# A change to a kernel

A Trainium2 kernel in raw Bass. Each change is traced through the code before it is run; then its result is given, and at the end why.

## The inputs

From the reference program:

~~~python
kernel_name = 'mk_gnn_resnorm_d4_gnn_r64_809bf7'
~~~

The reference program's inputs, by name, type and shape:

~~~text
x: float32 [100000, 64]
src: int32 [25000]
dst: int32 [25000]
edge_attr_32: float32 [25000, 32]
node_vec: float32 [100000]
L0_gnn_msg_w1: float32 [160, 64]
L0_gnn_msg_b1: float32 [64]
L0_gnn_msg_w2: float32 [64, 64]
L0_gnn_msg_b2: float32 [64]
L0_gnn_upd_w1: float32 [128, 64]
L0_gnn_upd_b1: float32 [64]
L0_gnn_upd_w2: float32 [64, 64]
L0_gnn_upd_b2: float32 [64]
L0_gnn_ln_g: float32 [64]
L0_gnn_ln_b: float32 [64]
L1_gnn_Wq: float32 [64, 64]
L1_gnn_bq: float32 [64]
L1_gnn_Wk: float32 [64, 64]
L1_gnn_bk: float32 [64]
L1_gnn_Wv: float32 [64, 64]
L1_gnn_bv: float32 [64]
L1_gnn_Wo: float32 [64, 64]
L1_gnn_bo: float32 [64]
L1_gnn_Wf: float32 [64, 64]
L1_gnn_bf: float32 [64]
L1_gnn_gamma: float32 [64]
L1_gnn_beta: float32 [64]
L3_gnn_W0: float32 [64, 64]
L3_gnn_b0: float32 [64]
L3_gnn_W1: float32 [64, 64]
L3_gnn_b1: float32 [64]
L3_gnn_W2: float32 [64, 64]
L3_gnn_b2: float32 [64]
~~~

## The kernel

This version passes the check below. Parts that the changes do not touch are left out, as marked.

~~~python
import concourse.bass as bass
from concourse import mybir
from contextlib import ExitStack
import itertools
F32 = mybir.dt.float32
I32 = mybir.dt.int32
BF16 = mybir.dt.bfloat16
ALU = mybir.AluOpType
ACT = mybir.ActivationFunctionType
AX = mybir.AxisListType
N = 100000
E = 25000
H = 64
ED = 32
# ... lines 15 to 18 left out
SW = 256
SLOTS = P * SW
LOGS = 15
LOGW = 8
IDB = 15
HALF = N // 2
PADKEY = 115000
FAR = float(1 << 20)
SORT_STEPS = 28
CT = 4
# ... lines 29 to 35 stand in the diff
CATC = slice(2, 2 + 2 * H)
RC = W + H
NP = 125
NPP = N // NP
G = NPP // STEPS
DW = G * H
# ... lines 42 to 52 stand in the diff
class Chain:
    def __init__(self, eng, sem, links=0):
        self.eng, self.sem, self.links, self.step, self.n = eng, sem, links, 0, 0
    def start(self, step):
        assert self.n in (0, self.links), (self.n, self.links)
        self.step, self.n = step, 0
    def __call__(self, ins):
        self.n += 1
        ins.then_inc(self.sem, 1)
        self.eng.wait_ge(self.sem, self.step * self.links + self.n)
SCOPES = itertools.count()
# ... lines 64 to 66 left out
    def sem(name):
        used.append(nc.alloc_semaphore(f"{name}_{n}"))
        return used[-1]
# ... lines 70 to 74 left out
    sb = lambda name, shape, dt=F32: ctx.enter_context(nc.sbuf_tensor(f"{name}_{n}", shape, dt))
    ps = lambda name, shape: ctx.enter_context(nc.psum_tensor(f"{name}_{n}", shape, F32))
    return sb, ps, sem
def rows_of(table):
    return table.rearrange("(p n) h -> p (n h)", p=NP)
def halves(table):
    return table.rearrange("n (two h) -> (n two) h", two=2)
def over_tiles(col, width, n):
    return col.unsqueeze(2).to_broadcast([col.shape[0], n, width])
# ... lines 84 to 87 left out
def load_constants(nc, g):
    with ExitStack() as ctx:
        sb, ps, sem = scope(nc, ctx)
        loaded = sem("constants_loaded")
# ... lines 92 to 101 left out
        def _(sp):
            n = [0]
            def load(dst, src):
                n[0] += 16
                sp.dma_start(dst, src).then_inc(loaded, 16)
            load(g["ident"][:, :], a["eye"])
            load(g["w_msg1"][:, :], a["L0_gnn_msg_w1"][0:2 * H, :])
            load(g["w_msg1e"][:, :], a["L0_gnn_msg_w1"][2 * H:2 * H + ED, :])
# ... lines 110 to 129 left out
            sp.wait_ge(loaded, n[0])
class XTables:
    def __init__(self, nc, g, sb, sem, begin, end):
        self.g, self.begin, self.end = g, begin, end
        self.x_in = sb("x_in", [NP, 2, DW])
        self.pair = sb("pair", [NP, 2, G, 2 * W])
        self.blanked, self.copied, self.woke, self.act_woke = sem("pair_blank"), sem("x_copied"), sem("x_load_woke"), sem("x_copy_woke")
        self.loaded = [sem("x_loaded_even"), sem("x_loaded_odd")]
        self.stored = [sem("pair_stored_even"), sem("pair_stored_odd")]
    def steps(self, eng):
        assert (self.end - self.begin) % 2 == 0
        for n in range(2):
            yield self.begin + n, n, n, 0
        with eng.Fori(1, (self.end - self.begin) // 2) as i:
            for b in range(2):
                yield i * 2 + (self.begin + b), i * 2 + b, b, i
    def blank(self, eng):
        pair = self.pair
        eng.memset(pair[:, :, :, 0:2], 0.0)
        eng.memset(pair[:, :, :, AC], 0.0)
        eng.memset(pair[:, :, :, RC:RC + 1], float(ROWS))
        eng.memset(pair[:, :, :, RC + 1:2 * W], 0.0).then_inc(self.blanked, 1)
    def load(self, eng):
        for it, n, b, k in self.steps(eng):
            if not first(n, 2):
                wake(eng, self.copied, n - 1, self.woke)
            eng.dma_start(self.x_in[:, b, :], rows_of(self.g["in"]["x"])[:, bass.ds(it * DW, DW)]).then_inc(self.loaded[b], 16)
    def build(self, act):
        act.wait_ge(self.blanked, 1)
        for it, n, b, k in self.steps(act):
            wake(act, self.loaded[b], (k + 1) * 16, self.act_woke)
            if not first(n, 2):
                wake(act, self.stored[b], k * 16, self.act_woke)
            act.activation(self.pair[:, b, :, XC], tiled(self.x_in[:, b, :], G), ACT.Copy).then_inc(self.copied, 1)
            act.wait_ge(self.copied, n + 1)
            act.dma_start(rows_of(self.g["XA0"])[:, bass.ds(it * (2 * G * W), 2 * G * W)],
# ... lines 166 to 168 left out
def sort_edges(nc, g):
    with ExitStack() as ctx:
        sb, ps, sem = scope(nc, ctx)
# ... lines 172 to 182 left out
        EPP = E // NP
        record = sb("record", [NP, EPP, ED + 1], I32)
        srcs = sb("srcs", [NP, EPP], I32)
# ... lines 186 to 197 left out
        def _(sp):
            sp.wait_ge(s_pad, 1)
            full = E // SW
            for q, name in enumerate(("dst", "src")):
                k = g["in"][name]
                sp.dma_start(keys[0:full, q, :], k[0:full * SW, :].rearrange("(p f) a -> p (f a)", f=SW)).then_inc(s_keys, 16)
                sp.dma_start(keys[full:full + 1, q, 0:E - full * SW],
                             k[full * SW:E, :].rearrange("(p f) a -> p (f a)", p=1)).then_inc(s_keys, 16)
            sp.dma_start(signs[:, :, :], g["in"]["signs"].rearrange("p (k f) -> p k f", k=LOGS)).then_inc(s_const, 16)
            sp.dma_start(record[:, :, 0:ED], g["in"]["edge_attr_32"].bitcast(I32).rearrange("(p e) f -> p e f", p=NP)).then_inc(s_rec, 16)
            sp.dma_start(srcs[:, :], g["in"]["src"].rearrange("(p e) a -> p (e a)", p=NP)).then_inc(s_rec, 16)
# ... lines 209 to 213 left out
            sp.dma_start(g["records"].rearrange("(p e) f -> p (e f)", p=NP), record[:, :, :].rearrange("p e f -> p (e f)")).then_inc(s_recs, 16)
# ... lines 215 to 230 left out
        def _(pool):
# ... lines 232 to 234 left out
            pool.iota(g["slot_row"][:, :].rearrange("p (c t) -> p c t", t=CT), pattern=[[CW, STEPS], [1, CT]], base=0, channel_multiplier=CT)
            pool.wait_ge(s_rec, 32)
            pool.tensor_copy(record[:, :, ED:ED + 1], srcs[:, :].unsqueeze(2)).then_inc(s_joined, 1)
# ... lines 238 to 261 left out
        def _(dve):
            link = Chain(dve, s_dve)
# ... lines 264 to 267 left out
            link(dve.tensor_scalar(tmp2[:, :, :], tmp[:, :, :], HALF, 256 - HALF, ALU.mult, ALU.add))
            link(dve.tensor_tensor(tmp3[:, :, :], keys[:, :, :], tmp2[:, :, :], ALU.add))
# ... lines 270 to 281 left out
            for k in range(1, LOGS + 1):
                s = signs[:, k - 1, :].unsqueeze(1).to_broadcast([P, 2, SW])
                link(dve.tensor_tensor(bufs[1 - at][:, :].rearrange("p (q f) -> p q f", q=2),
                                       bufs[at][:, :].rearrange("p (q f) -> p q f", q=2), s, ALU.mult))
# ... lines 286 to 308 left out
            link(dve.tensor_scalar(tmp2[:, :, :], tmp[:, :, :], -HALF, HALF - 256, ALU.mult, ALU.add))
            link(dve.tensor_scalar(tmp3[:, :, :], w, IDB, 0xFFFF, ALU.logical_shift_right, ALU.bitwise_and))
            link(dve.tensor_tensor(keys[:, :, :], tmp2[:, :, :], tmp3[:, :, :], ALU.add))
            link(dve.tensor_scalar(tmp[:, :, :], w, (1 << IDB) - 1, None, ALU.bitwise_and))
            link(dve.tensor_scalar(flt[:, :, 0, :], tmp[:, :, :], E - 1, None, ALU.min))
# ... lines 314 to 319 left out
            link(dve.scalar_tensor_tensor(flt[:, :, 1, :], same[:, :, :], FAR, keys[:, :, :], ALU.mult, ALU.add))
# ... lines 321 to 326 left out
            dve.tensor_scalar(g["scat_dst_agg"][:, :], g["scat_dst"][:, :], 2.0, 1.0, ALU.mult, ALU.add)
            dve.tensor_scalar(g["dst_x"][:, :], g["dst_id"][:, :], 2.0, None, ALU.mult)
# ... lines 329 to 337 left out
def fetch_records(nc, g):
    with ExitStack() as ctx:
        sb, ps, sem = scope(nc, ctx)
        buf = sb("gathered", [P, 2, CT, ED + 1], I32)
        ix = sb("index", [P, 2, CT], I32)
        tables = XTables(nc, g, sb, sem, SORT_STEPS, STEPS)
        got = [sem("rows_gathered_even"), sem("rows_gathered_odd")]
        ix_ready, w_pool, w_dve, kept = sem("index_staged"), sem("pool_woke"), sem("dve_woke"), sem("rows_kept")
        block = ctx.enter_context(nc.Block())
        @block.gpsimd
        def _(pool):
            for it, b, k in steps(pool):
                if not first(it, 2):
                    wake(pool, kept, it - 1, w_pool)
                stage(pool, ix, b, g["edge_id"], it, ix_ready, w_pool)
                wake(pool, ix_ready, it + 1, w_pool)
                gather_rows(pool, lambda t: buf[:, b, t, :], g["records"], ix, b, got[b])
        @block.vector
        def _(dve):
            tables.blank(dve)
            for it, b, k in steps(dve):
                wake(dve, got[b], (k + 1) * (16 * CT), w_dve)
                dve.tensor_copy(g["record"][:, bass.ds(it * CT, CT), :], buf[:, b, :, :]).then_inc(kept, 1)
        @block.sync
        def _(sp):
            tables.load(sp)
        @block.scalar
        def _(act):
            tables.build(act)
def first(it, n):
    return isinstance(it, int) and it < n
def scatter_steps(pool, gather, scatter):
    for it, b, k in steps(pool, 4):
# ... lines 371 to 377 stand in the diff
        if not first(it, 2):
            sp.wait_ge(used, it - 1)
        sp.dma_start(keep[:, b, :], g["keep"][row, bass.ds(it * CW, CW)].partition_broadcast(parts)).then_inc(loaded[b], 16)
        if dma:
            dma(it, b, k)
def messages(nc, g):
    with ExitStack() as ctx:
        sb, ps, sem = scope(nc, ctx)
        ends = sb("ends", [P, 2, CT, 2, H + 1])
        pair = sb("pair", [P, CT, 2 * H])
        ea = sb("edge_features", [P, 2, CT, ED], I32)
        tile = sb("fill_tile", [NP, 2, DW])
        ix = sb("ix", [P, 3, 2, CT], I32)
        catT = sb("catT", [P, CW])
        eaT = sb("eaT", [ED, CW])
        hT = sb("hT", [H, CW])
        mT = sb("mT", [H, CW])
        keep = sb("keep_row", [H, 2, CW])
        run = sb("running", [H, 2, CW])
        rows = sb("sum_rows", [P, 2, CT, W])
        pT = [ps("pT0", [P, CW]), ps("pT1", [P, CW])]
        pE = ps("pE", [ED, CW])
        pH = ps("pH", [H, CW])
        pM = ps("pM", [H, CW])
        pB = ps("pB", [P, CT * H])
        got = [sem("ends_gathered_even"), sem("ends_gathered_odd")]
        sent = [sem("sums_scattered_even"), sem("sums_scattered_odd")]
        loaded = [sem("keep_loaded_even"), sem("keep_loaded_odd")]
        ix_ready, turned, cat, eat, hid, act_h, msg, act_m = (sem(n) for n in (
# ... lines 407 to 409 left out
        w_pool, w_pe, w_dve = sem("pool_woke"), sem("pe_woke"), sem("dve_woke")
        paired, tiles_ready, filled = sem("ends_paired"), sem("fill_ready"), sem("filled")
        block = ctx.enter_context(nc.Block())
        src_ix = g["record"][:, :, ED:ED + 1]
        @block.gpsimd
        def _(pool):
            def gather(it, b, k):
                if not first(it, 2):
                    wake(pool, paired, it - 1, w_pool)
                    wake(pool, norms, it - 1, w_pool)
                pool.tensor_copy(ix[:, 0, b, :].unsqueeze(2), src_ix[:, bass.ds(it * CT, CT), :]).then_inc(ix_ready, 1)
                pool.tensor_copy(ix[:, 1, b, :], g["dst_id"][:, bass.ds(it * CT, CT)]).then_inc(ix_ready, 1)
                wake(pool, ix_ready, staged(it, 0), w_pool)
                gather_rows(pool, lambda t: ends[:, b, t, 0, :], g["in"]["x_norm"], ix[:, 0], b, got[b])
# ... lines 424 to 430 stand in the diff
                    wake(pool, sent[b], k * (16 * CT), w_pool)
                pool.tensor_copy(ix[:, 2, b, :], g["scat_dst_agg"][:, bass.ds(it * CT, CT)]).then_inc(ix_ready, 1)
                wake(pool, ix_ready, staged(it, 1), w_pool)
                wake(pool, rows_ready, it + 1, w_pool)
# ... lines 435 to 441 stand in the diff
                for n, name in enumerate(("A2", "A3")):
# ... lines 443 to 451 stand in the diff
                wake(pe, paired, it + 1, w_pe)
                wake(pe, ea_ready, it + 1, w_pe)
                for t in range(CT):
                    pe.transpose(pT[b][:, t * P:(t + 1) * P], pair[:, t, :], g["ident"][:, :])
                for t in range(CT):
                    last = pe.transpose(pE[:, t * P:(t + 1) * P], ea[:, b, t, :].bitcast(F32), g["ident"][:, :])
                last.then_inc(turned, 1)
                wake(pe, cat, it + 1, w_pe)
                pe.matmul(pH[:, :], g["w_msg1"][:, :], catT[:, :], start=True, stop=False)
# ... lines 461 to 482 left out
                if not first(it, 1):
                    act.wait_ge(msg, it)
                act.activation(hT[:, :], pH[:, :], ACT.Relu, bias=g["b_msg1"][:, 0:1]).then_inc(act_h, 1)
                act.wait_ge(msg, it + 1)
                if not first(it, 1):
                    act.wait_ge(scanned, it)
                act.activation(mT[:, :], pM[:, :], ACT.Identity, bias=g["b_msg2"][:, 0:1]).then_inc(act_m, 1)
        @block.vector
        def _(dve):
            dve.memset(rows[:, :, :, H:W], 0.0)
            dve.memset(tile[:, 0, :], 0.0)
            dve.tensor_copy(tiled(tile[:, 1, :], G), over_rows(g["r_c2"], NP, G)).then_inc(tiles_ready, 1)
            dve.tensor_scalar(g["src_x"][:, :], g["record"][:, :, ED], 2.0, None, ALU.mult)
            for it, b, k in steps(dve):
                if not first(it, 2):
                    wake(dve, turned, it - 1, w_dve)
                dve.tensor_copy(ea[:, b, :, :], g["record"][:, bass.ds(it * CT, CT), 0:ED]).then_inc(ea_ready, 1)
                wake(dve, got[b], (k + 1) * (16 * 2 * CT), w_dve)
                dve.tensor_copy(g["norm_src"][:, bass.ds(it * CT, CT)], ends[:, b, :, 0, H])
                dve.tensor_copy(g["norm_dst"][:, bass.ds(it * CT, CT)], ends[:, b, :, 1, H]).then_inc(norms, 1)
                wake(dve, turned, it + 1, w_dve)
                if not first(it, 1):
                    wake(dve, hid, it, w_dve)
                dve.tensor_copy(eaT[:, :], pE[:, :]).then_inc(eat, 1)
                wake(dve, act_m, it + 1, w_dve)
                wake(dve, loaded[b], (k + 1) * 16, w_dve)
# ... lines 509 to 512 left out
                dve.tensor_tensor_scan(run[:, b, :], keep[:, b, :], mT[:, :],
                                       0.0 if first(it, 1) else run[:, 1 - b, CW - 1:CW], ALU.mult, ALU.add).then_inc(scanned, 1)
                wake(dve, back, it + 1, w_dve)
                if not first(it, 2):
                    wake(dve, sent[b], k * (16 * CT), w_dve)
                dve.tensor_copy(rows[:, b, :, H], g["slot_row"][:, bass.ds(it * CT, CT)])
                dve.tensor_copy(rows[:, b, :, 0:H], tiled(pB[:, :], CT)).then_inc(rows_ready, 1)
def attention(nc, g):
    with ExitStack() as ctx:
        sb, ps, sem = scope(nc, ctx)
# ... lines 523 to 525 left out
        catT = sb("catT", [P, CW])
        qT = sb("qT", [H, CW])
        prod = sb("prod", [H, CW])
        clip = sb("clip", [P, CW])
        e_low = sb("e_low", [H, CW])
        mz = sb("mz", [P, CW])
        keep = sb("keep_row", [P, 2, CW])
        run = sb("running", [P, 2, CW])
# ... lines 534 to 536 left out
        pT = [ps("pT0", [P, CW]), ps("pT1", [P, CW])]
        pQ, pK, pV = ps("pQ", [H, CW]), ps("pK", [H, CW]), ps("pV", [H, CW])
        pS = ps("pS", [P, CW])
        pB = ps("pB", [P, CT * P])
        got = [sem("ends_gathered_even"), sem("ends_gathered_odd")]
        sent = [sem("sums_scattered_even"), sem("sums_scattered_odd")]
        loaded = [sem("keep_loaded_even"), sem("keep_loaded_odd")]
        ix_ready, turned, cat, qkv, q_ready, prod_ready, score, clipped, exped, weighed = (sem(n) for n in (
            "index_staged", "ends_turned", "cat_copied", "qkv_ready", "q_biased", "prod_ready", "score_summed", "score_clipped",
            "exp_ready", "values_weighed"))
        paired, kept = sem("ends_paired"), sem("src_rows_kept")
        scanned, back, rows_ready, s_dve = (sem(n) for n in ("scanned", "sums_turned_back", "sum_rows_ready", "dve_step"))
        w_pool, w_pe, w_dve = sem("pool_woke"), sem("pe_woke"), sem("dve_woke")
        block = ctx.enter_context(nc.Block())
        @block.gpsimd
# ... lines 552 to 558 stand in the diff
                    wake(pool, paired, it - 1, w_pool)
                    wake(pool, kept, it - 1, w_pool)
                pool.tensor_copy(ix[:, 0, b, :], g["src_x"][:, bass.ds(it * CT, CT)]).then_inc(ix_ready, 1)
                pool.tensor_copy(ix[:, 1, b, :], g["dst_x"][:, bass.ds(it * CT, CT)]).then_inc(ix_ready, 1)
                wake(pool, ix_ready, staged(it, 0), w_pool)
                gather_rows(pool, lambda t: ends[:, b, t, 0, :], halves(g["XA1"]), ix[:, 0], b, got[b])
                gather_rows(pool, lambda t: ends[:, b, t, 1, :], halves(g["XA1"]), ix[:, 1], b, got[b])
            def scatter(it, b, k):
                if not first(it, 2):
                    wake(pool, sent[b], k * (16 * CT), w_pool)
                pool.tensor_copy(ix[:, 2, b, :], g["scat_dst_agg"][:, bass.ds(it * CT, CT)]).then_inc(ix_ready, 1)
                wake(pool, ix_ready, staged(it, 1), w_pool)
                wake(pool, rows_ready, it + 1, w_pool)
# ... lines 572 to 583 stand in the diff
                wake(pe, paired, it + 1, w_pe)
                for t in range(CT):
                    last = pe.transpose(pT[b][:, t * P:(t + 1) * P], pair[:, t, :], g["ident"][:, :])
                last.then_inc(turned, 1)
                wake(pe, cat, it + 1, w_pe)
                if not first(it, 1):
                    wake(pe, weighed, it, w_pe)
                pe.matmul(pQ[:, :], g["wq"][:, :], catT[:, :], start=True, stop=True).then_inc(qkv, 1)
                pe.matmul(pK[:, :], g["wk"][:, :], catT[:, :], start=True, stop=True).then_inc(qkv, 1)
                pe.matmul(pV[:, :], g["wv"][:, :], catT[:, :], start=True, stop=True).then_inc(qkv, 1)
# ... lines 594 to 622 left out
        def _(dve):
            link = Chain(dve, s_dve, 2)
            dve.memset(rows[:, :, :, H:W], 0.0)
            for it, b, k in steps(dve):
# ... lines 627 to 633 left out
                dve.scalar_tensor_tensor(prod[:, :], pK[:, :], g["b_k"][:, 0:1], qT[:, :], ALU.add, ALU.mult).then_inc(prod_ready, 1)
# ... lines 635 to 640 left out
                dve.scalar_tensor_tensor(mz[0:H, :], pV[:, :], g["b_v"][:, 0:1], e_low[:, :], ALU.add, ALU.mult).then_inc(weighed, 1)
                wake(dve, weighed, it + 1, w_dve)
                wake(dve, loaded[b], (k + 1) * 16, w_dve)
# ... lines 644 to 646 left out
                    wake(dve, back, it - 1, w_dve)
                dve.tensor_tensor_scan(run[:, b, :], keep[:, b, :], mz[:, :],
                                       0.0 if first(it, 1) else run[:, 1 - b, CW - 1:CW], ALU.mult, ALU.add).then_inc(scanned, 1)
                wake(dve, back, it + 1, w_dve)
                sums = pB[:, :].rearrange("p (t c) -> p t c", t=CT)
                link(dve.tensor_scalar(z1[:, :, :], sums[:, :, H:P], 1.0, None, ALU.add))
                link(dve.reciprocal(rz[:, :, :], z1[:, :, :]))
                if not first(it, 2):
                    wake(dve, sent[b], k * (16 * CT), w_dve)
# ... lines 656 to 666 stand in the diff
    with ExitStack() as ctx:
        sb, ps, sem = scope(nc, ctx)
        got_rows = sb("got_rows", [P, 2, CT, H])
        scaled = sb("scaled", [P, 2, CT, H])
        ix = sb("ix", [P, 2, 2, CT], I32)
        xT = sb("xT", [H, 2, CW])
        keep = sb("keep_row", [H, 2, CW])
        run = sb("running", [H, 2, CW])
        normed = sb("normed", [P, CT, H])
# ... lines 676 to 678 left out
        pT = [ps("pT0", [H, CW]), ps("pT1", [H, CW])]
        pM = [ps("pM0", [H, CW]), ps("pM1", [H, CW])]
        pB = [ps("pB0", [P, CT * H]), ps("pB1", [P, CT * H])]
        got = [sem("rows_gathered_even"), sem("rows_gathered_odd")]
        sent = [sem("sums_out_even"), sem("sums_out_odd")]
        loaded = [sem("keep_loaded_even"), sem("keep_loaded_odd")]
        ix_ready, turned, copied, prod, scaled_up = (sem(n) for n in ("index_staged", "rows_turned", "turned_copied", "product_ready", "rows_scaled"))
        scanned, back, rows_ready, s_dve = (sem(n) for n in ("scanned", "sums_turned_back", "sum_rows_ready", "dve_step"))
        w_pool, w_pe, w_dve = sem("pool_woke"), sem("pe_woke"), sem("dve_woke")
        lone_ready, lone_sent = sem("lone_row_ready"), sem("lone_row_stored")
        block = ctx.enter_context(nc.Block())
        per_row = 16 * CT if scatter_to is not None else 16
        @block.gpsimd
        def _(pool):
            both = 2 if scatter_to is not None else 1
            def gather(it, b, k):
                if not first(it, 2):
                    wake(pool, scaled_up if weight is not None else turned, it - 1, w_pool)
                pool.tensor_copy(ix[:, 0, b, :], index[:, bass.ds(it * CT, CT)]).then_inc(ix_ready, 1)
                wake(pool, ix_ready, it * 2 - 1 if both == 2 and not first(it, 2) else it + 1, w_pool)
                gather_rows(pool, lambda t: got_rows[:, b, t, :], table, ix[:, 0], b, got[b])
            def scatter(it, b, k):
# ... lines 701 to 713 stand in the diff
        @block.sync
# ... lines 715 to 721 stand in the diff
            def turn(it, b, k):
                if weight is not None:
                    wake(pe, scaled_up, it + 1, w_pe)
                else:
                    wake(pe, got[b], (k + 1) * (16 * CT), w_pe)
                    if not first(it, 2):
                        wake(pe, scanned, it - 1, w_pe)
                for t in range(CT):
                    last = pe.transpose(pT[b][:, t * P:(t + 1) * P], src[:, b, t, :], g["ident"][:, :])
# ... lines 731 to 750 left out
        def _(act):
# ... lines 752 to 756 left out
            def put(it, b, k):
                act.wait_ge(rows_ready, it + 1)
                act.dma_start(rows_to[bass.ds(it * CW, CW), :].rearrange("(p t) h -> p t h", t=CT),
                              rows[:, b, :, :]).then_inc(sent[b], 16)
            if rows_to is not None:
                act.activation(lone[:, :], bias[0:1, :], ACT.Relu).then_inc(lone_ready, 1)
                act.wait_ge(lone_ready, 1)
                act.dma_start(rows_to[ROWS:ROWS + 1, :], lone[:, :]).then_inc(lone_sent, 16)
                act.wait_ge(lone_sent, 16)
            for now in lagged(act):
                if weight is not None and behind(*now, 0):
                    copy(*behind(*now, 0))
                if rows_to is not None and behind(*now, 2):
# ... lines 770 to 776 stand in the diff
                if weight is None:
                    return
                wake(dve, got[b], (k + 1) * (16 * CT), w_dve)
                if not first(it, 2):
                    wake(dve, turned, it - 1, w_dve)
                norm = g["norm_src"][:, bass.ds(it * CT, CT)]
                dve.tensor_tensor(scaled[:, b, :, :], got_rows[:, b, :, :], over_tiles(norm, H, CT), ALU.mult).then_inc(scaled_up, 1)
            def scan(it, b, k):
                wake(dve, prod if weight is not None else turned, it + 1, w_dve)
                wake(dve, loaded[b], (k + 1) * 16, w_dve)
# ... lines 787 to 790 left out
                dve.tensor_tensor_scan(run[:, b, :], keep[:, b, :], (pM if weight is not None else pT)[b][:, :],
                                       0.0 if first(it, 1) else run[:, 1 - b, CW - 1:CW], ALU.mult, ALU.add).then_inc(scanned, 1)
            link = Chain(dve, s_dve, 0 if weight is None else 2 if relu else 1)
            def take_rows(it, b, k):
# ... lines 795 to 797 left out
                if weight is not None:
                    norm = g["norm_dst"][:, bass.ds(it * CT, CT)]
                    link(dve.tensor_tensor(normed[:, :, :], sums, over_tiles(norm, H, CT), ALU.mult))
                    if relu:
                        link(dve.tensor_tensor(biased[:, :, :], normed[:, :, :], over_rows(bias, P, CT), ALU.add))
                if not first(it, 2):
                    wake(dve, sent[b], k * per_row, w_dve)
# ... lines 805 to 808 left out
                else:
                    dve.tensor_tensor(rows[:, b, :, :], normed[:, :, :], over_rows(bias, P, CT), ALU.add).then_inc(rows_ready, 1)
# ... lines 811 to 815 left out
def dense(nc, g, kind, x, agg, out, gather=None):
    mlp, attend = kind == "mlp", kind == "attend"
# ... lines 818 to 820 left out
    update = mlp or attend
    with ExitStack() as ctx:
        sb, ps, sem = scope(nc, ctx)
        xa = sb("xa", [NP, XB, G, 2 * W] if update else [NP, XB, 2, DW])
        z = sb("z", [NP, 2, DW])
        zsq = sb("zsq", [NP, DW])
        yw = 2 * W if mlp else H
        YC = XC if mlp else slice(0, H)
        y = sb("y", [NP, 2, G, yw])
        slot_rows = sb("slot_rows", [NP, XB, G])
        SUM, SQUARES, MEANSQ, NEGHALF, ROOT, TMP, INVERSE, THREE_HALVES = range(8)
        st = sb("stats", [NP, 8, 2, G])
        which = slice(0, 2) if update else slice(1, 2)
        MEAN, RSTD = 0, 1
        pst = ps("pst", [NP, 2, 2, 128])
        load = [sem(f"loaded{n}") for n in range(XB)]
        store = [sem("stored_even"), sem("stored_odd")]
        z_ready, z_squared, z_used, y_ready, s_set, s_dve, s_finish, s_pool, var_ready, root_ready = (sem(n) for n in (
            "z_ready", "z_squared", "z_used", "y_ready", "constants_ready", "dve_step", "dve_finish_step", "pool_step", "variance_ready", "root_ready"))
        w_pe, w_pool, w_dve, w_sp = sem("pe_woke"), sem("pool_woke"), sem("dve_woke"), sem("sp_woke")
        if update:
            hsq = sb("hsq", [NP, DW])
            d = sb("d", [NP, 2, DW])
            xb = sb("xb", [NP, 2, DW])
            u = sb("u", [NP, DW])
# ... lines 846 to 849 left out
            if mlp:
                h = sb("h", [NP, 2, DW])
                hT = [sb(f"hT{q}", [H + 1, QW]) for q in range(2)]
                pH = [ps(f"pH{q}", [H, 512]) for q in range(2)]
                pO = ps("pO", [NP, DW])
                pS = ps("pS", [NP, DW // 2])
                hid, act_h, silu, h_ready = sem("hidden_summed"), sem("hidden_ready"), sem("silu_ready"), sem("h_half_ready")
            else:
                xh = sb("xh", [NP, 2, DW])
                pO = [ps(f"pO{q}", [NP, DW]) for q in range(2)]
                wc = sb("w_centred", [2 * H, H])
                w_mean = sb("w_mean", [2 * H, 1])
                bias = sb("bias_centred", [P, H])
                bias_mean = sb("bias_mean", [P, 1])
                part = sb("bias_part", [P, 3, H], BF16)
                bias3 = sb("bias_parts", [BP[-1] + 1, 8, H], BF16)
# ... lines 866 to 871 stand in the diff
            ix = sb("index", [P, 2, CT], I32)
            got = [sem("fetched_even"), sem("fetched_odd")]
            ix_ready, kept = sem("index_staged"), sem("fetched_kept")
        block = ctx.enter_context(nc.Block())
        gq = G // QN
        LOADS = 16 if update else 32
        def dense_steps(eng):
            for it in range(PEELED):
                yield it, it % 2, it // 2, it % XB, it // XB
            with eng.Fori(0, (STEPS - PEELED) // XB) as i:
                for n in range(PEELED, PEELED + XB):
                    yield i * XB + n, n % 2, i * (XB // 2) + n // 2, n % XB, i + n // XB
        def phases(eng):
            yield from dense_steps(eng)
            for it in (STEPS, STEPS + 1):
                yield it, it % 2, it // 2, it % XB, it // XB
        def tail(it):
            return isinstance(it, int) and it >= STEPS
        @block.sync
        def _(sp):
            for it, b, k, xbuf, xk in dense_steps(sp):
                if not first(it, XB):
                    if update:
                        wake(sp, turned, (it - (XB - 1)) * QN, w_sp)
                        wake(sp, xb_ready, it - (XB - 1), w_sp)
                        if mlp:
# ... lines 898 to 900 left out
                if update:
                    sp.dma_start(xa[:, xbuf, :, :].rearrange("p n h -> p (n h)"), rows_of(x)[:, bass.ds(it * (2 * G * W), 2 * G * W)]).then_inc(load[xbuf], 16)
# ... lines 903 to 905 left out
        if update:
            @block.tensor
            def _(pe):
                def turn(it, xbuf, q):
                    if not (first(it, 1) and q < 2):
                        wake(pe, cat, it * QN + (q - 1), w_pe)
                    for j in range(gq):
                        last = pe.transpose(pT[q % 2][:, j * NP:(j + 1) * NP], xa[:, xbuf, q * gq + j, CATC], g["ident"][0:NP, 0:NP])
# ... lines 914 to 924 left out
                def project(it, b, q):
                    if mlp:
# ... lines 927 to 933 left out
                    for j in range(gq):
                        c = (q * gq + j) * H
                        last = pe.matmul(o[:, c:c + H], left[:, j * NP:(j + 1) * NP], right[:, :], start=mlp, stop=mlp or (q * gq + j) % 8 == 7)
                    last.then_inc(outp, 1)
                pe.wait_ge(s_set, 1)
                for it, b, k, xbuf, xk in dense_steps(pe):
                    if attend:
# ... lines 941 to 944 left out
                    if mlp:
# ... lines 946 to 961 left out
        def _(act):
            def copy(it, q):
                act.wait_ge(turned, it * QN + (q + 1))
                if not (first(it, 1) and q < 2):
                    act.wait_ge(hid if mlp else outp, it * QN + (q - 1))
# ... lines 967 to 977 left out
            def root(it):
                act.wait_ge(var_ready, it + 1)
                act.activation(st[:, ROOT, which, :], st[:, NEGHALF, which, :], ACT.Sqrt, scale=-2.0).then_inc(root_ready, 1)
            def put(it, b):
                act.wait_ge(y_ready, it + 1)
                act.dma_start(rows_of(out)[:, bass.ds(it * (G * yw), G * yw)], y[:, b, :, :].rearrange("p n h -> p (n h)")).then_inc(store[b], 16)
            if mlp:
                act.wait_ge(s_set, 1)
            def squares(it, b):
# ... lines 987 to 991 left out
                if update and not tail(it):
                    if mlp:
# ... lines 994 to 996 left out
                    act.activation(hsq[:, :], h[:, b, :] if mlp else pO[b][:, :], ACT.Square).then_inc(hsqd, 1)
# ... lines 998 to 1000 left out
            for it, b, k, xbuf, xk in phases(act):
                if mlp:
# ... lines 1003 to 1020 left out
                if update and not tail(it):
# ... lines 1022 to 1025 left out
                if update and not tail(it):
# ... lines 1027 to 1033 left out
            if mlp:
                squares(STEPS + 1, 1)
                put(STEPS - 2, 0)
            if not mlp:
                root(STEPS + 1)
            put(STEPS - 1, 1)
            for b in range(2):
                act.wait_ge(store[b], 16 * STEPS // 2)
        @block.gpsimd
        def _(pool):
            link = Chain(pool, s_pool, 12 if mlp else 1 if attend else 0)
            tail_link = Chain(pool, sem("pool_tail_step"))
            def inverse_root(it, link):
                wake(pool, var_ready, it + 1, w_pool)
                r, t = st[:, ROOT, :, :], st[:, TMP, :, :]
                for n in range(3):
                    link(pool.tensor_tensor(t, r, r, ALU.mult))
                    link(pool.tensor_tensor(t, t, st[:, NEGHALF, :, :], ALU.mult))
                    link(pool.tensor_tensor(t, t, st[:, THREE_HALVES, :, :], ALU.add))
                    last = pool.tensor_tensor(r, r, t, ALU.mult)
# ... lines 1054 to 1060 stand in the diff
                    continue
                link.start(it)
                if not update:
                    wake(pool, load[xbuf], (xk + 1) * LOADS, w_pool)
                    if not first(it, 2):
                        wake(pool, z_used, it - 1, w_pool)
                    pool.tensor_tensor(z[:, b, :], xa[:, xbuf, 0, :], xa[:, xbuf, 1, :], ALU.add).then_inc(z_ready, 1)
                    continue
                if mlp:
                    inverse_root(it, link)
                wake(pool, load[xbuf], (xk + 1) * LOADS, w_pool)
                if not first(it, 2):
                    wake(pool, z_ready if mlp else xh_ready, it - 1, w_pool)
                pool.tensor_tensor(tiled(xb[:, b, :], G), xa[:, xbuf, :, XC],
                                   over_rows(g["r_b" if mlp else "r_beta"], NP, G), ALU.add).then_inc(xb_ready, 1)
                wake(pool, d_ready, it + 1, w_pool)
                if not first(it, 1):
                    wake(pool, z_ready, it, w_pool)
                link(pool.tensor_tensor(tiled(u[:, :], G), tiled(d[:, b, :], G),
                                        over_rows(g["r_g" if mlp else "r_gamma"], NP, G), ALU.mult))
                if mlp:
                    wake(pool, xb_ready, it + 1, w_pool)
                else:
                    wake(pool, xh_ready, it + 1, w_pool)
                if not first(it, 2):
                    wake(pool, z_used, it - 1, w_pool)
                pool.tensor_tensor(z[:, b, :], u[:, :], (xb if mlp else xh)[:, b, :], ALU.add).then_inc(z_ready, 1)
                if gather:
                    if not first(it, 2):
                        wake(pool, kept, it - 1, w_pool)
# ... lines 1091 to 1096 stand in the diff
                dve.memset(y[:, :, :, 1:2], 0.0)
                dve.memset(y[:, :, :, W:2 * W], 0.0)
                dve.memset(hT[0][H:H + 1, :], 1.0)
                dve.memset(hT[1][H:H + 1, :], 1.0)
            setup = Chain(dve, sem("setup_step"))
            setup(dve.memset(st[:, :, :, :], 0.0))
            setup(dve.memset(st[:, THREE_HALVES, :, :], 1.5))
            if attend:
                setup(dve.tensor_reduce(w_mean[:, :], g["w_out"][:, :], AX.X, ALU.add))
                setup(dve.tensor_scalar(w_mean[:, :], w_mean[:, :], 1.0 / H, None, ALU.mult))
                setup(dve.tensor_scalar(wc[:, :], g["w_out"][:, :], w_mean[:, 0:1], None, ALU.subtract))
                setup(dve.tensor_tensor(bias[:, :], g["r_bf"][:, :], g["r_bo"][:, :], ALU.add))
                setup(dve.tensor_reduce(bias_mean[:, :], bias[:, :], AX.X, ALU.add))
                setup(dve.tensor_scalar(bias_mean[:, :], bias_mean[:, :], 1.0 / H, None, ALU.mult))
                setup(dve.tensor_scalar(bias[:, :], bias[:, :], bias_mean[:, 0:1], None, ALU.subtract))
                setup(dve.memset(bias3[:, :, :], 0.0))
                setup(dve.memset(ones3[:, :], 0.0))
                for n, row in enumerate(BP):
                    setup(dve.tensor_copy(part[:, n, :], bias[:, :]))
                    setup(dve.tensor_copy(bias3[row:row + 1, :, :], part[row:row + 1, n:n + 1, :].to_broadcast([1, 8, H])))
                    setup(dve.memset(ones3[row:row + 1, :], 1.0))
                    if n < 2:
# ... lines 1119 to 1125 stand in the diff
                return over_tiles(pst[:, kind, which, 0:G], H, G)
            def variance():
                s, m, v = st[:, SUM, which, :], st[:, MEANSQ, which, :], st[:, NEGHALF, which, :]
                dve.tensor_scalar(pst[:, MEAN, which, 0:G], s, 1.0 / H, None, ALU.mult)
                link(dve.scalar_tensor_tensor(m, s, 0.5 / (H * H), s, ALU.mult, ALU.mult))
                link(dve.scalar_tensor_tensor(v, st[:, SQUARES, which, :], -0.5 / H, m, ALU.mult, ALU.add))
                if mlp:
                    link(dve.tensor_scalar(v, v, 0.0, -EPS / 2, ALU.min, ALU.add))
                    shifted = st[:, TMP, which, :].bitcast(I32)
                    link(dve.tensor_scalar(shifted, v.bitcast(I32), 1, 2, ALU.logical_shift_left, ALU.logical_shift_right))
                    dve.tensor_scalar(st[:, ROOT, which, :].bitcast(I32), shifted, -1.0, float(0x5F3759DF - (1 << 22)), ALU.mult, ALU.add).then_inc(var_ready, 1)
                else:
                    dve.tensor_scalar(v, v, 0.0, -EPS / 2, ALU.min, ALU.add).then_inc(var_ready, 1)
            def finish(it, b):
                finish_link.start(it)
                wake(dve, root_ready, it + 1, w_dve)
                h_too = update and not tail(it)
                if mlp:
                    finish_link(dve.tensor_copy(pst[:, RSTD, which, 0:G], st[:, ROOT, which, :]))
                    if h_too:
                        dve.tensor_tensor(tiled(d[:, b, :], G), tiled(d[:, b, :], G), by(RSTD, 0), ALU.mult).then_inc(d_ready, 1)
                else:
                    r, t = st[:, INVERSE, which, :], st[:, TMP, which, :]
                    finish_link(dve.reciprocal(r, st[:, ROOT, which, :]))
                    finish_link(dve.tensor_tensor(t, r, r, ALU.mult))
# ... lines 1151 to 1156 stand in the diff
                            wake(dve, z_ready, it - 1, w_dve)
                        dve.tensor_tensor(tiled(d[:, b, :], G), tiled(pO[b][:, :], G), over_tiles(rstd[:, :], H, G), ALU.mult).then_inc(d_ready, 1)
                        wake(dve, xb_ready, it + 1, w_dve)
                        dve.tensor_tensor(xh[:, b, :], pO[b][:, :], xb[:, b, :], ALU.add).then_inc(xh_ready, 1)
                if not first(it, 2):
                    dve.tensor_tensor(y[:, b, :, YC], y[:, b, :, YC], by(RSTD, 1), ALU.mult).then_inc(y_ready, 1)
            for it, b, k, xbuf, xk in phases(dve):
                link.start(it)
                h_too = update and not tail(it)
                z_too = not first(it, 2)
                if h_too and mlp:
                    wake(dve, load[xbuf], (xk + 1) * LOADS, w_dve)
                    dve.tensor_copy(slot_rows[:, xbuf, :], xa[:, xbuf, :, RC])
                    for half in range(2):
                        n = slice(half * (G // 2), (half + 1) * (G // 2))
                        wake(dve, silu, it * 2 + (half + 1), w_dve)
                        dve.tensor_tensor(tiled(h[:, b, :], G)[:, n, :], tiled(pS[:, :], G // 2), xa[:, xbuf, n, XC], ALU.add).then_inc(h_ready, 1)
# ... lines 1174 to 1178 left out
                if h_too and mlp:
# ... lines 1180 to 1187 left out
                if not h_too and not z_too:
                    last = dve.memset(st[:, SUM, 1, :], 0.0)
                link(last)
                variance()
                if z_too:
                    if not first(it, 4):
                        wake(dve, store[b], (k - 1) * 16, w_dve)
                    if mlp:
                        dve.tensor_copy(y[:, b, :, 0], slot_rows[:, (xbuf + 2) % XB, :])
                    dve.tensor_tensor(y[:, b, :, YC], tiled(z[:, b, :], G), by(MEAN, 1), ALU.subtract).then_inc(z_used, 1)
                if h_too and mlp:
                    if not first(it, 2):
                        wake(dve, z_ready, it - 1, w_dve)
                    dve.tensor_tensor(tiled(d[:, b, :], G), tiled(h[:, b, :], G), by(MEAN, 0), ALU.subtract)
            finish(STEPS + 1, 1)
def program(nc, inputs, out):
    g = {"in": inputs}
    with ExitStack() as ctx:
        sb, ps, sem = scope(nc, ctx)
        for name, shape in (("ident", [P, P]), ("w_msg1", [2 * H, H]), ("w_msg1e", [ED, H]), ("w_msg2", [H, H]),
# ... lines 1208 to 1215 left out
        for name in ("edge_id", "scat_dst", "dst_id", "edge_id2", "scat_src", "slot_row", "scat_dst_agg", "dst_x", "src_x"):
            g[name] = sb(name, [P, TILES], I32)
        g["record"] = sb("record_of_slot", [P, TILES, ED + 1], I32)
# ... lines 1219 to 1223 left out
        g["records"] = dram("records", (E, ED + 1), I32)
# ... lines 1225 to 1228 left out
        for name in ("H1", "H2"):
            g[name] = dram(name, (ROWS + 1, H))
# ... lines 1231 to 1234 left out
        dense(nc, g, "mlp", g["XA0"], None, g["XA1"])
        attention(nc, g)
        dense(nc, g, "attend", g["XA1"], None, g["X2"], gather=(inputs["dst"], g["edge_id2"], g["dst_id2"]))
        spread(nc, g, g["X2"], g["dst_id2"], 1, scatter_to=g["A2"], scatter_ix=g["scat_src"])
        dense(nc, g, "add", g["X2"], g["A2"], g["X3"])
        spread(nc, g, g["X3"], g["record"][:, :, ED], 0, g["w_conv0"], g["r_c0"], relu=True, rows_to=g["H1"])
        spread(nc, g, g["H1"], g["src_row"], 0, g["w_conv1"], g["r_c1"], relu=True, rows_to=g["H2"])
        spread(nc, g, g["H2"], g["src_row"], 0, g["w_conv2"], g["r_c2"], scatter_to=g["A3"], scatter_ix=g["scat_dst"])
        dense(nc, g, "add", g["X3"], g["A3"], out)
def kernel(**inputs):
# ... lines 1245 to 1254 left out
    for n in ("src", "dst"):
        arrays[n] = arrays[n].reshape(E, 1)
# ... lines 1257 to 1265 left out
~~~

## The check

Each version is built for the chip and then run in the instruction-level simulator with its race detector on. The run must end, and the outputs must be finite and agree with the reference within bounds. A version can fail by a data race, a semaphore race, a deadlock, NaN or inf, wrong values, a read of memory that it has not written, or a refusal by the build. The simulator fills memory that was never written with NaN and refuses most reads of bytes that still belong to an earlier tile.

## Change 1, to the kernel above

~~~diff
--- before.py
+++ after.py
@@ -29,7 +29,9 @@
 STEPS = 50
 TILES = STEPS * CT
 CW = CT * P
-ROWS = STEPS * CW
+CHUNKS = -(-E // CW)
+assert CHUNKS in (STEPS - 1, STEPS)
+ROWS = CHUNKS * CW
 W = H + 2
 XC = slice(2, 2 + H)
 AC = slice(W, W + H)
@@ -42,11 +44,14 @@
 QN = 4
 QW = (G // QN) * NP
 def steps(eng, peeled=2):
+    peeled += (CHUNKS - peeled) % 2
     for it in range(peeled):
         yield it, it % 2, it // 2
-    with eng.Fori(0, (STEPS - peeled) // 2) as i:
-        yield i * 2 + peeled, 0, i + peeled // 2
-        yield i * 2 + (peeled + 1), 1, i + peeled // 2
+    with eng.Fori(0, (CHUNKS - peeled) // 2) as i:
+        for n in (peeled, peeled + 1):
+            yield i * 2 + n, n % 2, i + n // 2
+def times(b, count=CHUNKS):
+    return (count + 1 - b) // 2
 def wake(eng, sem, value, woke):
     eng.wait_ge(sem, value)
     eng.sem_inc(woke, 1)
@@ -371,7 +376,7 @@
         gather(it, b, k)
         if not first(it, 2):
             scatter(it - 2, b, k - 1)
-    for it in (STEPS - 2, STEPS - 1):
+    for it in (CHUNKS - 2, CHUNKS - 1):
         scatter(it, it % 2, it // 2)
 def load_keep(sp, g, row, parts, keep, loaded, used, dma=None):
     for it, b, k in steps(sp):
@@ -424,7 +429,7 @@
                 gather_rows(pool, lambda t: ends[:, b, t, 1, :], g["in"]["x_norm"], ix[:, 1], b, got[b])
             def staged(it, scatter):
                 if scatter:
-                    return 2 * STEPS + it + 1 if isinstance(it, int) and it >= STEPS - 2 else it * 3 + 7
+                    return 2 * CHUNKS + it + 1 if isinstance(it, int) and it >= CHUNKS - 2 else it * 3 + 7
                 return 2 * it + 2 if first(it, 2) else it * 3
             def scatter(it, b, k):
                 if not first(it, 2):
@@ -435,7 +440,7 @@
                 scatter_rows(pool, halves(g["XA0"]), lambda t: rows[:, b, t, :], ix[:, 2], b, sent[b])
             scatter_steps(pool, gather, scatter)
             for b in range(2):
-                pool.wait_ge(sent[b], 16 * CT * STEPS // 2)
+                pool.wait_ge(sent[b], 16 * CT * times(b))
         @block.sync
         def _(sp):
             def fill(it, b, k):
@@ -443,9 +448,10 @@
                     sp.dma_start(rows_of(g[name])[:, bass.ds(it * DW, DW)], tile[:, n, :]).then_inc(filled, 16)
             sp.wait_ge(tiles_ready, 1)
             load_keep(sp, g, 0, H, keep, loaded, scanned, fill)
+            fill(STEPS - 1, 0, 0)
             sp.wait_ge(filled, 16 * 2 * STEPS)
             for b in range(2):
-                sp.wait_ge(loaded[b], 16 * STEPS // 2)
+                sp.wait_ge(loaded[b], 16 * times(b))
         @block.tensor
         def _(pe):
             for it, b, k in steps(pe):
@@ -552,7 +558,7 @@
         def _(pool):
             def staged(it, scatter):
                 if scatter:
-                    return 2 * STEPS + it + 1 if isinstance(it, int) and it >= STEPS - 2 else it * 3 + 7
+                    return 2 * CHUNKS + it + 1 if isinstance(it, int) and it >= CHUNKS - 2 else it * 3 + 7
                 return 2 * it + 2 if first(it, 2) else it * 3
             def gather(it, b, k):
                 if not first(it, 2):
@@ -572,12 +578,12 @@
                 scatter_rows(pool, halves(g["XA1"]), lambda t: rows[:, b, t, :], ix[:, 2], b, sent[b])
             scatter_steps(pool, gather, scatter)
             for b in range(2):
-                pool.wait_ge(sent[b], 16 * CT * STEPS // 2)
+                pool.wait_ge(sent[b], 16 * CT * times(b))
         @block.sync
         def _(sp):
             load_keep(sp, g, 0, P, keep, loaded, scanned)
             for b in range(2):
-                sp.wait_ge(loaded[b], 16 * STEPS // 2)
+                sp.wait_ge(loaded[b], 16 * times(b))
         @block.tensor
         def _(pe):
             for it, b, k in steps(pe):
@@ -656,11 +662,11 @@
                 dve.tensor_tensor(rows[:, b, :, 0:H], sums[:, :, 0:H], rz[:, :, :], ALU.mult).then_inc(rows_ready, 1)
 def lagged(eng):
     yield from steps(eng, 4)
-    for it in (STEPS, STEPS + 1):
+    for it in (CHUNKS, CHUNKS + 1):
         yield it, it % 2, it // 2
 def behind(it, b, k, lag):
     j = it - lag
-    if isinstance(j, int) and not 0 <= j < STEPS:
+    if isinstance(j, int) and not 0 <= j < CHUNKS:
         return None
     return (j, b, k - 1) if lag == 2 else (j, 1 - b, k - 1 if b == 0 else k) if lag == 1 else (j, b, k)
 def spread(nc, g, table, index, keep_row, weight=None, bias=None, relu=False, scatter_to=None, scatter_ix=None, rows_to=None):
@@ -701,13 +707,13 @@
                 if not first(it, 2):
                     wake(pool, sent[b], k * (16 * CT), w_pool)
                 pool.tensor_copy(ix[:, 1, b, :], scatter_ix[:, bass.ds(it * CT, CT)]).then_inc(ix_ready, 1)
-                wake(pool, ix_ready, STEPS + it + 1 if isinstance(it, int) and it >= STEPS - 2 else it * 2 + 4, w_pool)
+                wake(pool, ix_ready, CHUNKS + it + 1 if isinstance(it, int) and it >= CHUNKS - 2 else it * 2 + 4, w_pool)
                 wake(pool, rows_ready, it + 1, w_pool)
                 scatter_rows(pool, scatter_to, lambda t: rows[:, b, t, :], ix[:, 1], b, sent[b])
             if scatter_to is not None:
                 scatter_steps(pool, gather, scatter)
                 for b in range(2):
-                    pool.wait_ge(sent[b], per_row * STEPS // 2)
+                    pool.wait_ge(sent[b], per_row * times(b))
             else:
                 for it, b, k in steps(pool):
                     gather(it, b, k)
@@ -715,7 +721,7 @@
         def _(sp):
             load_keep(sp, g, keep_row, H, keep, loaded, scanned)
             for b in range(2):
-                sp.wait_ge(loaded[b], 16 * STEPS // 2)
+                sp.wait_ge(loaded[b], 16 * times(b))
         @block.tensor
         def _(pe):
             src = scaled if weight is not None else got_rows
@@ -770,7 +776,7 @@
                     put(*behind(*now, 2))
             if rows_to is not None:
                 for b in range(2):
-                    act.wait_ge(sent[b], per_row * STEPS // 2)
+                    act.wait_ge(sent[b], per_row * times(b))
         @block.vector
         def _(dve):
             def scale(it, b, k):
@@ -866,6 +872,9 @@
                 ones3 = sb("ones", [BP[-1] + 1, NP], BF16)
                 rstd = sb("rstd_h", [NP, G])
                 xh_ready = sem("xh_ready")
+        else:
+            rstd_z = sb("rstd_z", [NP, 2, G])
+            rstd_ready = sem("rstd_ready")
         if gather:
             table, index, keep_in = gather
             fetched = sb("fetched", [P, 2, CT], I32)
@@ -1054,7 +1063,14 @@
                     if n < 2:
                         link(last)
                 last.then_inc(root_ready, 1)
+            def scale_y(it, b):
+                wake(pool, rstd_ready, it + 3, w_pool)
+                pool.tensor_tensor(tiled_y(b), tiled_y(b), over_tiles(rstd_z[:, b, :], H, G), ALU.mult).then_inc(y_ready, 1)
+            def tiled_y(b):
+                return y[:, b, :, :]
             for it, b, k, xbuf, xk in phases(pool):
+                if not update and not first(it, 3):
+                    scale_y(it - 3, 1 - b)
                 if tail(it):
                     if mlp:
                         inverse_root(it, tail_link)
@@ -1091,6 +1107,8 @@
                     stage(pool, ix, b, index, it, ix_ready, w_pool)
                     wake(pool, ix_ready, it + 1, w_pool)
                     gather_rows(pool, lambda t: fetched[:, b, t:t + 1], table, ix, b, got[b])
+            if not update:
+                scale_y(STEPS - 1, 1)
         @block.vector
         def _(dve):
             if mlp:
@@ -1119,7 +1137,7 @@
                         setup(dve.tensor_tensor(bias[:, :], bias[:, :], part[:, n, :], ALU.subtract))
             dve.sem_inc(s_set, 1)
             link = Chain(dve, s_dve, 5 if mlp else 3)
-            finish_link = Chain(dve, s_finish, 1 if mlp else 4)
+            finish_link = Chain(dve, s_finish, 1 if mlp else 4 if attend else 3)
             def row_stat(kind, which, rows):
                 return dve.tensor_reduce(st[:, kind, which, :], tiled(rows, G), AX.X, ALU.add)
             def by(kind, which):
@@ -1151,6 +1169,11 @@
                     finish_link(dve.tensor_tensor(t, t, st[:, NEGHALF, which, :], ALU.mult))
                     if h_too:
                         dve.scalar_tensor_tensor(rstd[:, :], st[:, TMP, 0, :], 1.5, st[:, INVERSE, 0, :], ALU.add, ALU.mult)
+                    if not update:
+                        if not first(it, 4):
+                            wake(dve, y_ready, it - 3, w_dve)
+                        dve.scalar_tensor_tensor(rstd_z[:, b, :], st[:, TMP, 1, :], 1.5, st[:, INVERSE, 1, :], ALU.add, ALU.mult).then_inc(rstd_ready, 1)
+                        return
                     finish_link(dve.scalar_tensor_tensor(pst[:, RSTD, 1, 0:G], st[:, TMP, 1, :], 1.5, st[:, INVERSE, 1, :], ALU.add, ALU.mult))
                     if h_too:
                         if not first(it, 2):
~~~

### Trace

1. The diff, in order.
- Constants: `CHUNKS` replaces `STEPS` for edge chunks; `ROWS` shrinks.
- `steps` pads its peel to match parity; `times` is new.
- `scatter_steps`, `staged`, `lagged`, `behind` and the final waits on `sent` and `loaded` move to `CHUNKS`.
- `messages` adds `fill(STEPS - 1, 0, 0)`.
- `dense` kind "add" gets `rstd_z` [125, 2, G] and semaphore `rstd_ready`. The final y multiply moves from VectorE to GpSimd as `scale_y`.
- `finish_link` has 3 links there, and `finish` returns early.

2. Constants. `CW` = 4 * 128 = 512, and 25000/512 rounds up to 49, so `CHUNKS` = 49 and the assertion holds. `ROWS` = 25088 covers all 25000 edges. `TILES` stays 200, so columns 196..199 of the slot tables lie outside every chunk.

3. `steps(eng)`: (49 - 2) % 2 = 1, so peel 3 and 23 trips.
- Trip 0 gives (3, b 1, k 1) and (4, b 0, k 2).
- Trip 11 gives (25, 1, 12) and (26, 0, 13).
- Trip 22 gives (47, 1, 23) and (48, 0, 24).

All match it%2 and it//2. `steps(eng, 4)` peels 5, with 22 trips ending in 47 and 48. `times(0)` = 25 and `times(1)` = 24, which match the even and odd chunk counts.

4. Scatter order. Within the loop, `scatter(it - 2, b, k - 1)` at it = 5 is scatter 3, k 1. It waits for `sent[1]` at 64, the one earlier odd scatter. The tail scatters 47 (b 1, k 23) and 48 (b 0, k 24).

`ix_ready` in `messages` and `attention` counts as follows:
- Gathers 0 and 1 reach 4, gather 2 reaches 6 = 2*3, scatter 0 reaches 7.
- Gather 48 reaches 144, scatter 46 reaches 145.
- Scatter 47 reaches 146 = 98 + 48, scatter 48 reaches 147.

In `spread` with scatter, gather 2 is 3, scatter 0 is 4, and scatter 47 is 97 = 49 + 48. All thresholds are exact.

5. `lagged` ends with (49, 1, 24) and (50, 0, 25). At 49, lag 2 gives (47, 1, 23) and lag 1 gives (48, 0, 24). At 50, lag 1 gives None and lag 2 gives (48, 0, 24). In the loop, n = 5 gives lag 1 (i*2+4, 0, i+2) and n = 6 gives (i*2+5, 1, i+2). Nothing is skipped or repeated.

6. Fill. The 49 chunks issue 98 DMAs, and `fill(STEPS - 1, 0, 0)` adds two: 100 * 16 = 1600 = `16 * 2 * STEPS`. A2 and A3 are fully initialised up to offset 50 * `DW`.

7. Does the smaller `ROWS` break the lone row? H1 and H2 have `ROWS + 1` rows. Chunks write rows 0..25087, and `rows_to[ROWS:ROWS + 1, :]` writes 25088. `blank` stores `float(ROWS)`, an exact fp32 integer, as the default slot. `slot_row` values used by processed chunks end at 25087. No unwritten row is addressed by these values.

8. Which whole-table accesses remain? `fetch_records` writes `g["record"][:, bass.ds(it * CT, CT), :]` for 49 chunks only, columns 0..195. `messages` still executes `dve.tensor_scalar(g["src_x"][:, :], g["record"][:, :, ED], 2.0, None, ALU.mult)`, reading 200 columns. No printed line writes record columns 196..199 now; the allocation lines left out near it cannot be consulted.

So four columns hold the simulator's fill. Their operand dtype is I32, so the bit pattern is an integer and not a float NaN; VectorE converts it to a finite fp32, per the Trainium skill's VectorE page, which says integer operands are converted. The result goes to `src_x` columns 196..199. `attention` reads `src_x` by `bass.ds(it * CT, CT)` with it at most 48, so the garbage is never used as an address. This is an actual read of unwritten memory, but the described means of detection is the NaN fill, which an int32 read does not expose. It remains the main risk.

9. Other per-slot tables: `norm_src`, `norm_dst` and the record index in `spread` are sliced per chunk in the printed code. `dst_x` and `scat_dst_agg` come from sort output, which this diff does not shorten. The `attend` gather still runs all 50 steps.

10. `finish` for "add". The chain is reciprocal, square, and multiply by `NEGHALF`: three links, equal to the new constant, so `start` asserts n = 3. `rstd_z[:, b, :]` follows the third link's wait, so TMP and INVERSE are landed. For it = 0 and 1 the stats come from `memset(st..., 0.0)` and `variance`, so ROOT is finite; those two results are overwritten unread.

11. Pairing. `finish(it)` makes `rstd_ready` = it + 1. Output j belongs to finish j + 2, and `scale_y(j)` waits for j + 3, which is exact. Pool phase it calls `scale_y(it - 3, 1 - b)`, with j running 0..48, then `scale_y(STEPS - 1, 1)`. The last wait is 52 = finishes 0..51. Parity: j and j + 2 share b.

Is `rstd_z` overwritten early? `finish(it)` waits for `y_ready` at it - 3, which is `scale_y(it - 4)`, the previous user of that slot. Closed.

12. y ordering. VectorE writes `y[:, b]` with the subtract, then finishes that phase. The later `rstd_ready` completes behind it, as the skill's PSUM page gives VectorE a strict FIFO and the finish waits lie between. GpSimd multiplies each partition in place and raises `y_ready`; ScalarE's `put` waits for it, and the next subtract waits for `store[b]`. The operands are all SBUF, and `over_tiles` gives [125, G, 64]; `yw` = H makes `tiled_y` the same shape.

13. Deadlock? Pool phase it needs finish(it - 1), which needs root and variance of it - 1 and hence z of chunk it - 3, already made by Pool. VectorE finish(it) needs `scale_y(it - 4)` from Pool phase it - 1, which needs finish(it - 2). The dependency only goes backwards. The left-out ScalarE placement of `put` before or after `root` cannot be checked, but put(j) required finish(j + 2) earlier too. At the end `root(STEPS + 1)` precedes `put(STEPS - 1, 1)`, so finish 51, the last scale and the store can all proceed.

14. Weighing. Counts, parity, row bounds and the new GpSimd handshake all hold. The riskiest access is the full-width `src_x` computation over four unwritten record columns; its integer type and the per-chunk reads of `src_x` keep it out of every output. The forecast is a pass, with option G the principal alternative.

Verdict before the run: it passes the check (chance of passing: 60 in 100).

### Result

The version read memory that it had not written, or went out of bounds.

~~~text
RuntimeError: Attempt to read data for sbuf tensor record_of_slot_0 (id: 46) accessed memory that's partially uninitialized
~~~

## Trying a fix

Step 8 names the fault: `record_of_slot_0` is `g["record"]`, and the `src_x` multiply in `messages` reads columns 196..199, which no chunk fills now. The check refuses the read despite I32. The multiply must stop at `CHUNKS * CT` = 196, the columns that `attention` uses.

~~~diff
--- before.py
+++ after.py
@@ -499,5 +499,5 @@
             dve.memset(tile[:, 0, :], 0.0)
             dve.tensor_copy(tiled(tile[:, 1, :], G), over_rows(g["r_c2"], NP, G)).then_inc(tiles_ready, 1)
-            dve.tensor_scalar(g["src_x"][:, :], g["record"][:, :, ED], 2.0, None, ALU.mult)
+            dve.tensor_scalar(g["src_x"][:, 0:CHUNKS * CT], g["record"][:, 0:CHUNKS * CT, ED], 2.0, None, ALU.mult)
             for it, b, k in steps(dve):
                 if not first(it, 2):
~~~

The multiply now reads and writes columns 0..195, all filled by the 49 chunks of `fetch_records`. The last slice of `src_x` that `attention` reads is 192..195, so nothing printed needs the rest. No count or space changes. The first fault stopped the run early: a left-out whole-table access, perhaps around `src_row`, or the new `scale_y` handshake in the "add" kind may still fail. A pass is likelier than not. Chance of passing: 70 in 100.

The patched version passed the check.

The pass confirms that the bounded multiply removes the refused read, and that the counts and the `scale_y` handshake pass this check with it; the patched version was not run on a chip. It cures the fault, adds no wait and gives up only `src_x` columns 196..199, which no printed line uses. The forecast's risk around `src_row` was a guess at left-out lines, and no failure appeared.

## Why change 1 failed

The rule is the check's own: a version can fail by a read of memory that it has not written, whatever the dtype and whether or not the result is used. Before the change, 50 chunks of 4 columns from `fetch_records` filled all 200 columns, so the whole-table read was covered.

On a chip the extra columns would hold stale integers, and `src_x` columns 196..199 would be garbage. `attention` reads `src_x` only at `it * CT` with it at most 48, so nothing uses them: only the checker objects, by the code; not run.

The trace in hindsight. Step 8 went wrong. It found the exact line and columns and even called the access "an actual read of unwritten memory", then left it as the main risk and not a failure because "the described means of detection is the NaN fill, which an int32 read does not expose". That assumed NaN values were the only way to detect it. The check lists "a read of memory that it has not written" as a failure apart from "NaN or inf". That sentence and the 49-chunk writer pointed to a failure before the run, unless a left-out line filled the columns; the message shows that none did.

Step 14 repeated the error by treating a read that stays out of the outputs as a pass. The patched version leaves the `scale_y` handshake unchanged and passed the check. The other counts, `times`, the `ix_ready` thresholds and 1600 for `filled`, recount correctly.

To carry over. When a loop that fills a table is shortened, look for every read of it that reaches past the new count, whole-table reads first, and either bound that read or write the remaining part before it. An unwritten read can fail this check even where the dtype is integer and the result is never used.
